# Selective-scan mixer layer followed by a top-2 mixture-of-experts layer

A Trainium2 kernel in raw Bass, and a series of changes to it. Each change is traced through the code, then its result is given.

The kernel runs on five queues ordered by counted semaphores, in two phases over 4096 tokens. `phase1` walks eight chunks of 512 tokens in trips of 64 slots; one trip holds the scan of chunk `loop`, the projections of `loop + 1`, the norm of `loop + 2` and the output work of `loop - 1`. Three PSUM banks `A` pass between TensorE and its readers through `full` and `free`, while `bY` collects the state sum of each chunk's first 128 tokens by way of `hs`. Pool then scatters each routed row of `xf` into `xs_d` by an indirect DMA. `phase2` takes 71 expert tiles of 128 rows through four `xt` slots, adds each result into `sh_d` by an accumulating scatter on the Pool queue, and normalises the sums into the output.

## The inputs

The reference program's inputs, by name, type and shape:

~~~text
L0_attn_x: float32 [4, 1024, 256]
L0_attn_norm_w: float32 [256]
L0_attn_in_proj_w: float32 [256, 1024]
L0_attn_conv_w: float32 [512, 1, 4]
L0_attn_dt_w: float32 [512, 512]
L0_attn_dt_b: float32 [512]
L0_attn_A_log: float32 [512, 16]
L0_attn_B_w: float32 [512, 16]
L0_attn_C_w: float32 [512, 16]
L0_attn_D_skip: float32 [512]
L0_attn_out_proj_w: float32 [512, 256]
L0_ffn_gate_w: float32 [256, 8]
L0_ffn_Wg: float32 [8, 256, 704]
L0_ffn_Wu: float32 [8, 256, 704]
L0_ffn_Wd: float32 [8, 704, 256]
L0_ffn_Sg: float32 [256, 352]
L0_ffn_Su: float32 [256, 352]
L0_ffn_Sd: float32 [352, 256]
~~~

## The kernel

This version passes the check below. Parts that the changes do not touch are left out, as marked.

~~~python
from contextlib import ExitStack
import concourse.bass as bass
from concourse import mybir
F32 = mybir.dt.float32
I32 = mybir.dt.int32
U32 = mybir.dt.uint32
ALU = mybir.AluOpType
ACT = mybir.ActivationFunctionType
AX = mybir.AxisListType
P = 128
DM = 256
DI = 512
NS = 16
TAPS = 4
E = 8
TOPK = 2
FI = 704
SI = 352
NTOK = 4096
CH = 512
NCH = NTOK // CH
J = CH // P
KD = DM // P
ND = DI // P
SLOTS = NS * ND
CAP = NTOK + P
NT = NTOK * TOPK // P + E - 1
RW = DM + 8
TOK, P1, P2, I1 = DM, DM + 1, DM + 2, DM + 3
SPARE = E * CAP
EPS_LN = 1e-5
EPS_RMS = 1e-6
SIT = [(t * P, min(P, SI - t * P)) for t in range((SI + P - 1) // P)]
FIT = [(t * P, min(P, FI - t * P)) for t in range((FI + P - 1) // P)]
NSI = len(SIT)
FH = FI // 2
LOGEXP = "natural_log_exp_and_others"
LEAD = {"xnT0": 61, "xnT1": 62}
PROJ = {"gate0": 0, "gate1": 2, "gate2": 9, "gate3": 11, "inner0": 13, "inner1": 15, "inner2": 17, "inner3": 19,
        "cv0": 21, "cv1": 24, "cv2": 27, "cv3": 30, "bT": 33, "dt0": 36, "bc": 38, "dt1": 40, "dt2": 44, "dt3": 49}
POST = {"y0": 4, "y1": 6, "y2": 7, "y3": 8, "out0": 10, "out1": 16, "xfT0": 47, "xfT1": 48, "logit": 51, "sg0": 52, "sg1": 54, "sg2": 56,
        "su0": 57, "rank": 58, "su1": 59, "su2": 63, "sd0": SLOTS + 3, "sd1": SLOTS + 5}
POST_END = SLOTS + 12
NA, NH, NQ = 2, 2, 3
THIRD = (0, 1, 2, 2)
AHEAD_ACT, AHEAD_POOL, AHEAD_ROW = NA - 1, 3, 12
NR = NB = 4
# ... lines 48 to 54 left out
PLACE = bank_table()
def build(nc, x, norm_w, in_proj_w, conv_w, dt_w, dt_b, A_log, B_w, C_w, D_skip, out_proj_w,
# ... lines 57 to 59 left out
    x1_d = nc.dram_tensor("x1_scratch", (NTOK, DM), F32).ap()
    sh_d = nc.dram_tensor("sum_scratch", (NTOK + P, DM), F32).ap()
    xs_d = nc.dram_tensor("expert_in_scratch", (SPARE + E * P, RW), F32).ap()
    b_d = nc.dram_tensor("b_scratch", (NCH * NS, CH), F32).ap()
    with ExitStack() as top:
        def sem(name):
            return top.enter_context(nc.semaphore(name))
        def sbp(name, shape, dt=F32):
            return top.enter_context(nc.sbuf_tensor(name, shape, dt))
# ... lines 69 to 90 left out
def phase1(nc, sem, x_rows, norm_w, in_proj_w, conv_w, dt_w, dt_b, A_log, B_w, C_w, D_skip,
           out_proj_w, gate_w, Sg, Su, Sd, b_d, x1_d, sh_d, xs_d, ident, base, padi, iota_e, te, tab):
    with ExitStack() as ctx:
        def sb(name, shape, dt=F32):
            return ctx.enter_context(nc.sbuf_tensor(name, shape, dt))
        def bank(name):
            return ctx.enter_context(nc.psum_tensor(name, [P, 512], F32))
# ... lines 98 to 184 left out
        A = [bank(f"A{i}") for i in range(NQ)]
        full = [sem(f"full{i}") for i in range(NQ)]
        free = [sem(f"free{i}") for i in range(NQ)]
        s_w = sem("s_w"); s_w2 = sem("s_w2"); s_c = sem("s_c"); s_id = sem("s_id"); s_cst = sem("s_cst"); s_an = sem("s_an")
        s_x = sem("s_x"); s_p0v = sem("s_p0v"); s_p0r = sem("s_p0r"); s_p0n = sem("s_p0n"); s_xn = sem("s_xn")
        s_ln = sem("s_ln"); s_sil = sem("s_sil"); s_ssil = sem("s_ssil"); s_dt = sem("s_dt"); s_u = sem("s_u")
        s_bb = sem("s_bb"); s_bs = sem("s_bs"); s_bl = [sem(f"s_bl{i}") for i in range(NR)]; s_a = sem("s_a"); s_scan = sem("s_scan")
        s_ht = sem("s_ht"); s_y = sem("s_y"); s_hl = sem("s_hl")
        s_xr = sem("s_xr"); s_o1 = sem("s_o1"); s_o2 = sem("s_o2"); s_o3 = sem("s_o3"); s_x1 = sem("s_x1")
        s_l1 = sem("s_l1"); s_l2 = sem("s_l2"); s_l3 = sem("s_l3"); s_xf = sem("s_xf"); s_x1s = sem("s_x1s")
        s_hd = sem("s_hd"); s_ex = sem("s_ex"); s_ln0 = sem("s_ln0"); s_ln1 = sem("s_ln1"); s_ln2 = sem("s_ln2")
        s_cx = sem("s_cx"); s_nx = sem("s_nx"); s_co = sem("s_co"); s_no = sem("s_no"); s_cl = sem("s_cl"); s_nl = sem("s_nl")
        s_cr = sem("s_cr"); s_cp = sem("s_cp"); s_te = sem("s_te"); s_on = sem("s_on"); s_rt = sem("s_rt"); s_hs = sem("s_hs"); s_ya = sem("s_ya"); s_y0 = sem("s_y0")
        s_m = sem("s_m"); s_e2 = sem("s_e2"); s_pos = sem("s_pos"); s_sc = sem("s_sc"); s_shs = sem("s_shs")
        s_pad = sem("s_pad"); s_padd = sem("s_padd"); s_z = sem("s_z"); s_tk = sem("s_tk")
        def at(name, c):
            return A[PLACE[name, c][0]]
        def fullsem(name, c):
            return full[PLACE[name, c][0]]
        def freesem(name, c):
            return free[PLACE[name, c][0]]
        def room(e, name, c):
            b, n = PLACE[name, c]
            if n > 1:
                e.wait_ge(free[b], n - 1)
        def filled(e, name, c):
            b, n = PLACE[name, c]
            e.wait_ge(full[b], n)
        def emptied(e, name, c):
            b, n = PLACE[name, c]
            e.wait_ge(free[b], n)
        def summed(e, m):
            if m % J:
                e.wait_ge(s_y, (J - 1) * (m // J) + m % J)
            else:
                e.wait_ge(s_hs, m // J + 1)
        def rows_of(d, c):
            return d[c * CH:(c + 1) * CH, :].rearrange("(j p) d -> p j d", p=P)
        def sp_lead(e, k, c):
            if k == 44:
                if c:
                    e.wait_ge(s_xn, J * c)
                e.dma_start(xp[:], rows_of(x_rows, c)).then_inc(s_x, 16)
        def sp_proj(e, k, c):
            if k == 37:
                emptied(e, "bT", c)
                e.dma_start(b_d[c * NS:(c + 1) * NS, :], bT[0:NS, :]).then_inc(s_bs, 16)
# ... lines 232 to 240 left out
        def sp_row(e, c, n):
# ... lines 242 to 244 left out
            if used > 0:
                e.wait_ge(s_bb, used)
            e.dma_start(br[:, n % NR, :], b_d[c * NS + n:c * NS + n + 1, :].broadcast_to([P, CH])).then_inc(s_bl[n % NR], 16)
        def sp_main(e, c, k):
            if k % ND == 0:
# ... lines 250 to 267 left out
        def pe_lead(e, k, c):
            for h in range(KD):
                b = f"xnT{h}"
                if k == LEAD[b]:
                    e.wait_ge(s_xn, J * (c + 1))
                    room(e, b, c)
                    for j in range(J):
                        i = e.transpose(at(b, c)[:, j * P:(j + 1) * P], xn[:, j, h * P:(h + 1) * P], ident[:])
                    i.then_inc(fullsem(b, c), 1)
# ... lines 277 to 326 left out
            if k == PROJ["bc"]:
                room(e, "bc", c)
                emptied(e, "bT", c)
                for j in range(J):
                    i = e.transpose(at("bc", c)[:, j * 2 * NS:(j + 1) * 2 * NS], bT[:, j * P:(j + 1) * P], ident[0:2 * NS, 0:2 * NS])
                i.then_inc(fullsem("bc", c), 1)
        def pe_post(e, k, c):
            par = c % 2
            for d in range(ND):
                b = f"y{d}"
                if k == POST[b]:
                    e.wait_ge(s_y, (J - 1) * NS * (c + 1))
                    e.wait_ge(s_y0, c + 1)
                    room(e, b, c)
                    for j in range(J):
                        i = e.transpose(at(b, c)[:, j * P:(j + 1) * P], yT[par][:, j, d * P:(d + 1) * P], ident[:])
                    i.then_inc(fullsem(b, c), 1)
            for h in range(2):
                b = f"out{h}"
                for q in range(2 * ND):
                    if k == POST[b] + q // 2:
                        if q == 0:
                            room(e, b, c)
                            if h == 0:
                                emptied(e, "y3", c)
                        j, kk = 2 * h + q // ND, q % ND
                        i = e.matmul(at(b, c)[:, (j % 2) * DM:(j % 2 + 1) * DM], xc[par][:, kk, j * P:(j + 1) * P], w_out[:, kk, :],
                                     start=(kk == 0), stop=(kk == ND - 1))
                        if q == 2 * ND - 1:
                            i.then_inc(fullsem(b, c), 1)
            for h in range(KD):
                b = f"xfT{h}"
                if k == POST[b]:
                    e.wait_ge(s_xf, J * (c + 1))
                    room(e, b, c)
                    for j in range(J):
                        i = e.transpose(at(b, c)[:, j * P:(j + 1) * P], xf[:, j, h * P:(h + 1) * P], ident[:])
# ... lines 364 to 419 left out
                summed(e, g - ND - NH)
            for q in range(ND):
                i = e.transpose(bH[g % NH][:, q * P:(q + 1) * P], hh[:, (n - 1) % 2, q, d * P:(d + 1) * P], ident[:])
            i.then_inc(s_ht, 1)
        def pe_add(e, c, k):
            n, d = divmod(k, ND)
            q = c * NS + n - 1
            if d != 2 or q < 0:
                return
            e.wait_ge(s_hs, q + 1)
            if q % NS == 0 and q:
                e.wait_ge(s_y0, q // NS)
            e.matmul(bY[:], ident[:], hs[:, q % 2, :], start=(q % NS == 0), stop=(q % NS == NS - 1)).then_inc(s_ya, 1)
        def act_lead(e, k, c):
            if k == 52:
                e.wait_ge(s_p0v, c + 1)
                e.activation(r0[:], va[:], ACT.Ln).then_inc(s_ln0, 1)
                e.wait_ge(s_ln0, c + 1)
                e.activation(r0[:], r0[:], ACT.Exp, scale=-0.5).then_inc(s_p0r, 1)
            if k == 59:
                e.wait_ge(s_p0n, c + 1)
                if c:
                    filled(e, "xnT1", c - 1)
                for j in range(J):
                    e.activation(xn[:, j, :], xp[:, j, :], ACT.Identity, scale=r0[:, j:j + 1], bias=nmr[:, j:j + 1]).then_inc(s_xn, 1)
            for h in range(KD):
                if k == 62 + h:
                    filled(e, f"xnT{h}", c)
                    e.copy(xnT[:, h, :], at(f"xnT{h}", c)[:]).then_inc(freesem(f"xnT{h}", c), 1)
        def act_proj(e, k, c):
            par = c % 2
            for d in range(ND):
                if k == (2, 4, 11, 13)[d]:
                    filled(e, f"gate{d}", c)
                    if d == 0 and c:
                        emptied(e, f"inner{ND - 1}", c - 1)
                    e.copy(sg[:, d, :], at(f"gate{d}", c)[:]).then_inc(freesem(f"gate{d}", c), 1)
            if k == 13:
                emptied(e, "gate3", c)
                e.activation(sg[:].rearrange("p d t -> p (d t)"), sg[:].rearrange("p d t -> p (d t)"), ACT.Silu).then_inc(s_sil, 1)
                e.preload_act_table_set(LOGEXP)
            for d in range(ND):
                if k == (24, 27, 30, 33)[d]:
                    filled(e, f"cv{d}", c)
                    if c >= 2:
                        filled(e, "out1", c - 2)
                    e.copy(xc[par][:, d, :], at(f"cv{d}", c)[:]).then_inc(freesem(f"cv{d}", c), 1)
            if k == 36:
                filled(e, "bT", c)
                if c:
                    e.wait_ge(s_bs, 16 * c)
                e.copy(bT[:], at("bT", c)[0:2 * NS, :]).then_inc(freesem("bT", c), 1)
            if k == 39:
                filled(e, "bc", c)
                if c >= 2:
                    e.wait_ge(s_y, (J - 1) * NS * (c - 1))
                e.copy(bc[par][:].rearrange("p j s -> p (j s)"), at("bc", c)[:, 0:J * 2 * NS]).then_inc(freesem("bc", c), 1)
            for m in range(ND):
                if k == (40, 44, 48, 53)[m]:
# ... lines 479 to 481 left out
                    e.activation(u[par][:, m, :], at(f"dt{m}", c)[:], ACT.Relu, bias=b_dt[:, m:m + 1])
                    e.activation(dt[par][:, m, :], at(f"dt{m}", c)[:], ACT.Abs, bias=b_dt[:, m:m + 1]).then_inc(freesem(f"dt{m}", c), 1)
                if k == (41, 45, 49, 54)[m]:
                    emptied(e, f"dt{m}", c)
# ... lines 486 to 489 left out
        def act_post(e, k, c):
# ... lines 491 to 517 left out
            for h in range(KD):
                if k == 48 + h:
                    filled(e, f"xfT{h}", c)
                    e.copy(xfT[:, h, :], at(f"xfT{h}", c)[:]).then_inc(freesem(f"xfT{h}", c), 1)
            if k == 58:
                e.wait_ge(s_m, c + 1)
                e.activation(e2[:], dif[:], ACT.Exp).then_inc(s_e2, 1)
            for t, (i0, n) in enumerate(SIT):
                if k == (54, 56, 58)[t]:
                    filled(e, f"sg{t}", c)
                    e.copy(sgs[0:n, t, :], at(f"sg{t}", c)[0:n, :]).then_inc(freesem(f"sg{t}", c), 1)
            if k == 58:
                emptied(e, "sg2", c)
# ... lines 531 to 533 left out
            for h in range(2):
                if k == SLOTS + (5, 7)[h]:
                    filled(e, f"sd{h}", c)
                    e.wait_ge(s_x1, c + 1)
                    e.copy(sh[:, 2 * h:2 * h + 2, :].rearrange("p j d -> p (j d)"), at(f"sd{h}", c)[:]).then_inc(freesem(f"sd{h}", c), 1)
            if k == SLOTS + 7:
                emptied(e, "sd0", c)
# ... lines 541 to 555 left out
        def act_sum(e, c, k):
            n, d = divmod(k, ND)
            q = c * NS + n - 1
            if d or q < 0:
                return
            e.wait_ge(s_ht, J * q + 1)
            if q >= 2:
                e.wait_ge(s_ya, q - 1)
            if n == 1:
                emptied(e, "bc", c)
            cs = q // NS
            e.activation(hs[:, q % 2, :], bH[(c * SLOTS + k) % NH][:], ACT.Identity, scale=bc[cs % 2][:, 0, NS + q % NS:NS + q % NS + 1]).then_inc(s_hs, 1)
        def act_summed(e, c, k):
            if k == 3 and c:
                e.wait_ge(s_ya, NS * c)
                e.copy(yT[(c - 1) % 2][:, 0, :], bY[:]).then_inc(s_y0, 1)
        def dve_lead(e, k, c):
            if k == 48:
                e.wait_ge(s_x, 16 * (c + 1))
                for j in range(J):
                    i = e.bn_stats(st[:, j, :], xp[:, j, :])
                i.then_inc(s_cx, 1)
            if k == 49:
                e.wait_ge(s_cx, 2 * c + 1)
                if c:
                    e.wait_ge(s_p0n, c)
                for j in range(J):
                    i = e.bn_aggr(mv[:, j, :], st[:, j, :])
                i.then_inc(s_cx, 1)
        def dve_proj(e, k, c):
            for d in range(ND):
                if k == (16, 18, 20, 22)[d]:
                    e.wait_ge(s_hd, c + 1)
                    e.wait_ge(s_sil, c + 1)
                    filled(e, f"inner{d}", c)
                    e.tensor_tensor(xin[:, d, TAPS - 1:], sg[:, d, :], at(f"inner{d}", c)[:], ALU.mult).then_inc(freesem(f"inner{d}", c), 1)
        def dve_post(e, k, c):
            par = c % 2
            for d in range(ND):
                if k == POST[f"y{d}"] + 1:
                    filled(e, f"y{d}", c)
                    e.scalar_tensor_tensor(out=xc[par][:, d, :], in0=xc[par][:, d, :], scalar=dskip[:, d:d + 1], in1=at(f"y{d}", c)[:],
                                           op0=ALU.mult, op1=ALU.add).then_inc(freesem(f"y{d}", c), 1)
            for h in range(2):
                if k == (16, 22)[h]:
                    emptied(e, f"out{h}", c)
                    for j in (2 * h, 2 * h + 1):
                        i = e.bn_stats(st2[:, j, :], on[:, j, :])
                    i.then_inc(s_co, 1)
            if k == 23:
                e.wait_ge(s_co, 3 * c + 2)
                if c:
                    e.wait_ge(s_l3, c)
                for j in range(J):
# ... lines 610 to 624 left out
            if k == 53:
# ... lines 626 to 628 left out
                for j in range(J):
                    i = e.max(mx[:, j, :], lg[:, j, :])
                i.then_inc(s_cr, 1)
            if k == 54:
                e.wait_ge(s_cr, 4 * c + 1)
                for j in range(J):
                    i = e.max_index(ix[:, j, :], mx[:, j, :], lg[:, j, :])
                i.then_inc(s_cr, 1)
            if k == 56:
                e.wait_ge(s_cr, 4 * c + 3)
                for kk in range(TOPK):
                    i = e.tensor_tensor(oh[:, kk, :, :], iota_e[:].unsqueeze(1).broadcast_to([P, J, E]),
                                        ixf[:, :, kk:kk + 1].broadcast_to([P, J, E]), ALU.is_equal)
                i.then_inc(s_cr, 1)
            if k == 59:
                filled(e, "rank", c)
                e.tensor_tensor(pos8[:], at("rank", c)[:, 0:J * E].rearrange("p (j e) -> p j e", e=E),
                                base[:].unsqueeze(1).broadcast_to([P, J, E]), ALU.add).then_inc(s_cp, 1)
            if k == 60:
                e.wait_ge(s_cp, 3 * c + 1)
# ... lines 649 to 692 left out
        def table_ends(e):
# ... lines 694 to 699 left out
            e.tensor_tensor(cnt[:], base[:], capf[:], ALU.subtract).then_inc(s_te, 1)
            e.wait_ge(s_te, 2)
            e.tensor_copy(padi[:], padf[:]).then_inc(s_pad, 1)
            e.tensor_scalar(cnti[:], cnt[:], float(P - 1), None, ALU.add).then_inc(s_te, 1)
            e.wait_ge(s_te, 3)
            e.tensor_single_scalar(nti[:], cnti[:], P.bit_length() - 1, ALU.arith_shift_right).then_inc(s_te, 1)
            e.wait_ge(s_te, 4)
            e.tensor_copy(ntf[:], nti[:]).then_inc(s_te, 1)
            e.wait_ge(s_te, 5)
            e.tensor_tensor_scan(cum[:], one8[:], ntf[:], 0.0, ALU.mult, ALU.add).then_inc(s_te, 1)
        def table_tiles(e):
            each = [P, NT + 1, E]
            e.wait_ge(s_te, 6)
            e.tensor_tensor(ge[:], tif[:].unsqueeze(2).broadcast_to(each), cum[:].unsqueeze(1).broadcast_to(each), ALU.is_ge).then_inc(s_te, 1)
            each = [1, NT + 1, E]
            e.wait_ge(s_te, 7)
            e.tensor_reduce(te[:], ge[:], AX.X, ALU.add)
            e.tensor_tensor(gn[:], ge[0:1], ntf[0:1].unsqueeze(1).broadcast_to(each), ALU.mult).then_inc(s_te, 1)
            e.wait_ge(s_te, 8)
            e.tensor_scalar(tab[:, 0, :], te[0:1], float(E - 1), None, ALU.min)
            e.tensor_scalar(tr[:], te[0:1], float(CAP), None, ALU.mult)
            e.tensor_reduce(tp[:], gn[:], AX.X, ALU.add).then_inc(s_te, 1)
            e.wait_ge(s_te, 9)
            e.tensor_tensor(tp[:], tif[0:1], tp[:], ALU.subtract).then_inc(s_te, 1)
            e.wait_ge(s_te, 10)
            e.scalar_tensor_tensor(out=tab[:, 1, :], in0=tp[:], scalar=float(P), in1=tr[:], op0=ALU.mult, op1=ALU.add)
        def pool_lead(e, k, c):
            if k == 50:
                e.wait_ge(s_cx, 2 * c + 2)
                if c:
                    e.wait_ge(s_xn, J * c)
                e.tensor_scalar(va[:], mv[:, :, 1], 1.0 + EPS_RMS, EPS_LN * EPS_RMS, ALU.mult, ALU.add).then_inc(s_p0v, 1)
            if k == 54:
                newton(e, s_p0r, s_nx, s_p0n, c, mv, va, r0, tn, nmr)
        def pool_proj(e, k, c):
# ... lines 735 to 738 left out
                if c % 2:
                    e.tensor_copy(xin[:, :, 0:TAPS - 1], xin[:, :, CH:CH + TAPS - 1]).then_inc(s_hd, 1)
                else:
                    e.memset(xin[:, :, 0:TAPS - 1], 0.0).then_inc(s_hd, 1)
            for m in range(ND):
                if k == (43, 47, 51, 56)[m]:
                    e.wait_ge(s_ln, ND * c + m + 1)
                    e.tensor_tensor(dt[par][:, m, :], dt[par][:, m, :], u[par][:, m, :], ALU.add).then_inc(s_dt, 1)
                if k == (44, 48, 52, 57)[m]:
                    e.wait_ge(s_dt, ND * c + m + 1)
                    emptied(e, f"cv{m}", c)
                    e.tensor_tensor(u[par][:, m, :], dt[par][:, m, :], xc[par][:, m, :], ALU.mult).then_inc(s_u, 1)
        def pool_post(e, k, c):
            if k == 24:
                e.wait_ge(s_co, 3 * c + 3)
                if c:
                    e.wait_ge(s_xf, J * c)
                e.tensor_scalar(va2[:], mv2[:, :, 1], 1.0, EPS_LN, ALU.mult, ALU.add).then_inc(s_o1, 1)
            if k == 28:
                newton(e, s_o2, s_no, s_o3, c, mv2, va2, r2, tn2, nmr2)
            if k == 37:
                e.wait_ge(s_cl, 2 * c + 2)
                e.tensor_scalar(va2[:], mv2[:, :, 1], 1.0, EPS_LN, ALU.mult, ALU.add).then_inc(s_l1, 1)
            if k == 41:
                newton(e, s_l2, s_nl, s_l3, c, mv2, va2, r2, tn2, nmr2)
            if k == 55:
                e.wait_ge(s_cr, 4 * c + 2)
                e.tensor_tensor(dif[:], mx[:, :, 1], mx[:, :, 0], ALU.subtract)
                e.tensor_copy(ixf[:], ix[:, :, 0:TOPK]).then_inc(s_cr, 1)
            if k == 50:
                e.wait_ge(s_xf, J * (c + 1))
                e.iota(xf[:].bitcast(I32)[:, :, TOK], [[P, J]], base=c * CH, channel_multiplier=1).then_inc(s_tk, 1)
            if k == 57:
                e.wait_ge(s_cr, 4 * c + 4)
                e.tensor_tensor(mm_[:, 0:J, :], oh[:, 0, :, :], oh[:, 1, :, :], ALU.add).then_inc(s_m, 1)
            if k == 61:
                e.wait_ge(s_e2, c + 1)
                e.tensor_scalar(e2p[:], e2[:], 1.0, None, ALU.add)
                e.wait_ge(s_cp, 3 * c + 1)
                for kk in range(TOPK):
                    i = e.tensor_tensor(prd[:, kk, :, :], oh[:, kk, :, :], pos8[:], ALU.mult)
                i.then_inc(s_cp, 1)
            if k == SLOTS:
                e.wait_ge(s_cp, 3 * c + 3)
                if c:
                    e.wait_ge(s_sc, 16 * J * TOPK * c)
                e.tensor_copy(posl[:], posf[:]).then_inc(s_pos, 1)
                e.tensor_tensor(xf[:, :, P2], e2[:], xf[:, :, P1], ALU.mult)
                e.tensor_copy(xf[:, :, I1], ixf[:, :, 0]).then_inc(s_rt, 1)
            if k == 33:
                e.wait_ge(s_on, c + 1)
                e.wait_ge(s_xr, 16 * (c + 1))
                e.tensor_tensor(xr[:].rearrange("p j d -> p (j d)"), xr[:].rearrange("p j d -> p (j d)"),
                                on[:].rearrange("p j d -> p (j d)"), ALU.add).then_inc(s_x1, 1)
            for j in range(J):
                if k == SLOTS + 2 + 2 * j:
                    e.wait_ge(s_pos, c + 1)
                    e.wait_ge(s_xf, J * (c + 1))
                    e.wait_ge(s_rt, c + 1)
                    e.wait_ge(s_tk, c + 1)
                    for kk in range(TOPK):
                        e.indirect_dma_start(out=xs_d, out_offset=bass.IndirectOffsetOnAxis(ap=posl[:, j, kk:kk + 1], axis=0),
                                             in_=xf[:, j, :], in_offset=None).then_inc(s_sc, 16)
        def pool_input(e, c, k):
            n, d = divmod(k, ND)
# ... lines 804 to 808 left out
            if g >= NB:
                e.wait_ge(s_scan, g - NB + 1)
            e.tensor_tensor(bb[:, k % NB, :], u[c % 2][:, d, :], br[:, n % NR, :], ALU.mult).then_inc(s_bb, 1)
        def pool_main(e, c, k):
            if k + AHEAD_POOL < SLOTS:
# ... lines 814 to 818 left out
        def pool_last(e, c, n):
            e.wait_ge(s_scan, c * SLOTS + n * ND + ND)
            e.tensor_copy(hl[:, n, :], hh[:, n % 2, :, CH - 1]).then_inc(s_hl, 1)
        block = ctx.enter_context(nc.Block())
        @block.sync
        def _(e):
            e.dma_start(w_in[:], in_proj_w.rearrange("(k p) n -> p k n", p=P)).then_inc(s_w, 16)
            e.dma_start(w_nm[:], norm_w.rearrange("(k p) -> p k", p=P), allow_slow_non_contiguous=True).then_inc(s_w, 16)
            e.dma_start(w_cv[:], conv_w.rearrange("(k p) a t -> p k (a t)", p=P)).then_inc(s_w, 16)
            e.dma_start(w_bc[:, :, 0:NS], B_w.rearrange("(k p) n -> p k n", p=P)).then_inc(s_w, 16)
            e.dma_start(w_bc[:, :, NS:2 * NS], C_w.rearrange("(k p) n -> p k n", p=P)).then_inc(s_w, 16)
            e.dma_start(b_dt[:], dt_b.rearrange("(k p) -> p k", p=P), allow_slow_non_contiguous=True).then_inc(s_w, 16)
            e.dma_start(a_log[:], A_log.rearrange("(k p) n -> p k n", p=P)).then_inc(s_w, 16)
            e.dma_start(dskip[:], D_skip.rearrange("(k p) -> p k", p=P), allow_slow_non_contiguous=True).then_inc(s_w, 16)
            for loop in range(-2, NCH + 2):
                if loop == -1:
                    late_weights(e)
                if loop == 2:
                    spare_rows(e)
                if loop == 0:
                    for n in range(AHEAD_ROW // ND):
                        sp_row(e, 0, n)
                for k in range(SLOTS):
                    if 0 <= loop < NCH:
                        sp_main(e, loop, k)
                    if 0 <= loop + 1 < NCH:
                        sp_proj(e, k, loop + 1)
                    if 0 <= loop - 1 < NCH:
                        sp_post(e, k, loop - 1)
                    if loop + 2 < NCH:
                        sp_lead(e, k, loop + 2)
            e.wait_ge(s_x1s, 16 * NCH)
            e.wait_ge(s_shs, 16 * NCH)
            e.wait_ge(s_z, 16 * (E + 1))
        @block.gpsimd
        def _(e):
            e.memset(ident[:], 0.0).then_inc(s_c, 1)
            e.memset(below[:], 1.0).then_inc(s_c, 1)
            e.memset(ones[:], 1.0).then_inc(s_c, 1)
            e.memset(zro[:], 0.0).then_inc(s_c, 1)
            e.memset(one8[:], 1.0).then_inc(s_c, 1)
            e.memset(mm_[:, J, :], 0.0).then_inc(s_c, 1)
            e.memset(xf[:, :, DM:], 0.0).then_inc(s_c, 1)
            e.iota(iota_i[:], [[1, E]], base=0, channel_multiplier=0).then_inc(s_c, 1)
            e.iota(capi[:], [[CAP, E]], base=0, channel_multiplier=0).then_inc(s_c, 1)
            e.iota(iop[:], [[0, 1]], base=0, channel_multiplier=1).then_inc(s_c, 1)
            e.iota(tii[:], [[1, NT + 1]], base=0, channel_multiplier=0).then_inc(s_c, 1)
            e.wait_ge(s_c, 11)
            e.iota(zro[:].bitcast(I32)[:, TOK:TOK + 1], [[0, 1]], base=NTOK, channel_multiplier=1).then_inc(s_id, 1)
            e.affine_select(out=ident[:], in_=ident[:], compare_op=ALU.not_equal, fill=1.0, base=0, pattern=[[-1, P]], channel_multiplier=1).then_inc(s_id, 1)
            e.affine_select(out=below[:], in_=below[:], compare_op=ALU.is_gt, fill=0.0, base=0, pattern=[[1, P]], channel_multiplier=-1).then_inc(s_id, 1)
            e.wait_ge(s_id, 3)
            e.wait_ge(s_cst, 4)
            for loop in range(-2, NCH + 2):
                if loop == 0:
                    for k in range(AHEAD_POOL):
                        pool_input(e, 0, k)
                for k in range(SLOTS):
                    if 0 <= loop < NCH:
                        pool_main(e, loop, k)
                    if 0 <= loop - 2 and SLOTS + k < POST_END:
                        pool_post(e, SLOTS + k, loop - 2)
                    if 0 <= loop + 1 < NCH:
                        pool_proj(e, k, loop + 1)
                    if 0 <= loop - 1 < NCH:
                        pool_post(e, k, loop - 1)
                    if loop + 2 < NCH:
                        pool_lead(e, k, loop + 2)
                if 0 <= loop < NCH and loop % 2 == 0:
                    pool_last(e, loop, NS - 1)
            e.wait_ge(s_pad, 1)
            for x_ in range(E):
                e.indirect_dma_start(out=xs_d, out_offset=bass.IndirectOffsetOnAxis(ap=padi[:, x_:x_ + 1], axis=0),
                                     in_=zro[:], in_offset=None).then_inc(s_padd, 16)
            e.wait_ge(s_padd, 16 * E)
            e.wait_ge(s_sc, 16 * J * TOPK * NCH)
        @block.scalar
        def _(e):
            e.wait_ge(s_w, 16 * 8)
            e.activation(a_exp[:], a_log[:], ACT.Exp).then_inc(s_an, 1)
            e.wait_ge(s_an, 1)
            e.mul(a_neg[:], a_exp[:], -1.0).then_inc(s_an, 1)
            e.wait_ge(s_an, 2)
            e.preload_act_table_set(LOGEXP)
            for loop in range(-2, NCH + 2):
                if loop == 0:
                    for k in range(AHEAD_ACT):
                        act_decay(e, 0, k)
                for k in range(SLOTS):
                    if 0 <= loop < NCH:
                        act_main(e, loop, k)
                    if 0 <= loop < NCH or loop == NCH and k < ND:
                        act_sum(e, loop, k)
                        act_summed(e, loop, k)
                    if 0 <= loop - 2 and SLOTS + k < POST_END:
                        act_post(e, SLOTS + k, loop - 2)
                    if 0 <= loop + 1 < NCH:
                        act_proj(e, k, loop + 1)
                    if 0 <= loop - 1 < NCH:
                        act_post(e, k, loop - 1)
                    if loop + 2 < NCH:
                        act_lead(e, k, loop + 2)
        @block.tensor
        def _(e):
            e.wait_ge(s_id, 3)
            e.wait_ge(s_cst, 4)
            for loop in range(-2, NCH + 2):
                for k in range(SLOTS):
                    if 0 <= loop < NCH or loop == NCH and k < ND:
                        pe_main(e, loop, k)
                        pe_add(e, loop, k)
                    if 0 <= loop - 2 and SLOTS + k < POST_END:
                        pe_post(e, SLOTS + k, loop - 2)
                    if 0 <= loop + 1 < NCH:
                        if loop == -1 and k == PROJ["bT"]:
                            e.wait_ge(s_w2, 16 * (5 + NSI))
                        pe_proj(e, k, loop + 1)
                    if 0 <= loop - 1 < NCH:
                        pe_post(e, k, loop - 1)
                    if loop + 2 < NCH:
                        pe_lead(e, k, loop + 2)
        @block.vector
        def _(e):
            e.wait_ge(s_c, 11)
            e.wait_ge(s_w, 16 * 8)
            for k in range(KD):
                i = e.tensor_scalar(w_in[:, k, :], w_in[:, k, :], w_nm[:, k:k + 1], None, ALU.mult)
            i.then_inc(s_cst, 1)
            e.tensor_copy(iota_e[:], iota_i[:]).then_inc(s_cst, 1)
            e.tensor_copy(base[:], capi[:]).then_inc(s_cst, 1)
            e.wait_ge(s_id, 3)
            for d in range(ND):
                for k in range(TAPS):
                    i = e.tensor_scalar(w_tap[:, d, k, :], ident[:], w_cv[:, d, k:k + 1], None, ALU.mult)
            i.then_inc(s_cst, 1)
            e.wait_ge(s_cst, 4)
            for loop in range(-2, NCH + 2):
                for k in range(SLOTS):
                    if 0 <= loop < NCH:
                        dve_scan(e, loop, k)
                    if 0 <= loop < NCH or loop == NCH and k < ND:
                        dve_sum(e, loop, k)
                    if 0 <= loop - 2 and SLOTS + k < POST_END:
                        dve_post(e, SLOTS + k, loop - 2)
                    if 0 <= loop + 1 < NCH:
                        dve_proj(e, k, loop + 1)
                    if 0 <= loop - 1 < NCH:
                        dve_post(e, k, loop - 1)
                    if loop + 2 < NCH:
                        dve_lead(e, k, loop + 2)
                    if loop == NCH + 1 and k == 4:
                        table_ends(e)
                    if loop == NCH + 1 and k == 5:
                        table_tiles(e)
def phase2(nc, sem, Wg, Wu, Wd, x1_d, sh_d, xs_d, out_rows, ident, te, tab):
    with ExitStack() as ctx:
        def sb(name, shape, dt=F32):
            return ctx.enter_context(nc.sbuf_tensor(name, shape, dt))
        def bank(name):
            return ctx.enter_context(nc.psum_tensor(name, [P, 512], F32))
        NF = len(FIT)
        NB4 = 4
        NX = 4
        UT = 4
        NU = NTOK // P // UT
# ... lines 984 to 1011 left out
        def pe_expert(e, t):
            return e.value_load(tab[0:1, 0, t:t + 1], min_val=0, max_val=E - 1)
# ... lines 1014 to 1026 left out
        def pe_up(e, t, ex):
            if t:
                e.wait_ge(s_h, t)
            pe_inner(e, ex, t, w_u, bU, s_gu)
# ... lines 1031 to 1066 left out
        def unit_rows(d, u):
            return d[u * UT * P:(u + 1) * UT * P, :].rearrange("(j p) d -> p j d", p=P)
# ... lines 1069 to 1086 left out
        def pool_stats(e, u):
            e.wait_ge(s_st, 2 * u + 2)
            e.tensor_scalar(va[:, u, :], mv[:, u, :, 1], 1.0, EPS_LN, ALU.mult, ALU.add).then_inc(s_va, 1)
            newton(e, s_rr, s_nn, s_nm, u, mv[:, u], va[:, u], rr[:, u], tn, nm[:, u])
        def act_root(e, u):
# ... lines 1092 to 1095 left out
        def act_norm(e, u):
            e.wait_ge(s_nm, u + 1)
            for q in range(UT):
                e.activation(acc[:, u, q, :], acc[:, u, q, :], ACT.Identity, scale=rr[:, u, q:q + 1], bias=nm[:, u, q:q + 1]).then_inc(s_no3, 1)
        block = ctx.enter_context(nc.Block())
        @block.sync
        def _(e):
            n = NF - 1
            for x_ in range(E):
                o = x_ * KD * FI
                e.dma_start(w_g[:, o:o + KD * FI].rearrange("p (k n) -> p k n", k=KD), Wg[x_].rearrange("(k p) n -> p k n", p=P)).then_inc(s_wt, 16)
                e.dma_start(w_u[:, o:o + KD * FI].rearrange("p (k n) -> p k n", k=KD), Wu[x_].rearrange("(k p) n -> p k n", p=P)).then_inc(s_wt, 16)
                o = x_ * NF * DM
                e.dma_start(w_d[:, o:o + n * DM].rearrange("p (k n) -> p k n", k=n), Wd[x_][0:n * P, :].rearrange("(k p) n -> p k n", p=P)).then_inc(s_wt, 16)
                e.dma_start(w_d[0:FI - n * P, o + n * DM:o + NF * DM], Wd[x_][n * P:FI, :]).then_inc(s_wt, 16)
                e.wait_ge(s_wt, 64 * (x_ + 1))
            for u in range(NU):
                e.dma_start(x1s[:, u, :, :], unit_rows(x1_d, u)).then_inc(s_x1u, 16)
            e.wait_ge(s_dn, NT)
            e.wait_ge(s_ys, 16 * NT)
            for u in range(NU):
                e.dma_start(acc[:, u, :, :], unit_rows(sh_d, u)).then_inc(s_acc[u], 16)
            for u in range(NU):
                e.wait_ge(s_o, UT // 2 * (u + 1))
                e.dma_start(unit_rows(out_rows, u), x1s[:, u, :, :]).then_inc(s_out, 16)
            e.wait_ge(s_out, 16 * NU)
        @block.gpsimd
        def _(e):
            for t in range(-1, NT + 1):
                if t + 1 < NT:
                    if t + 1 >= NX:
                        e.wait_ge(s_tx, t + 2 - NX)
                        e.wait_ge(s_gt, t + 2 - NX)
                        e.wait_ge(s_ys, 16 * (t + 2 - NX))
                    row = e.value_load(tab[0:1, 1, t + 1:t + 2], min_val=0, max_val=SPARE + (E - 1) * P)
                    e.dma_start(xt[:, (t + 1) % NX, :], xs_d[bass.ds(row, P), :]).then_inc(s_in[(t + 1) % NX], 16)
                if t >= 1:
                    e.wait_ge(s_in[(t - 1) % NX], 16 * ((t - 1) // NX + 1))
                    e.wait_ge(s_yt, t)
                    if t >= 2:
                        e.wait_ge(s_ys, 16 * (t - 1))
                    e.indirect_dma_start(out=sh_d, out_offset=bass.IndirectOffsetOnAxis(ap=xt[:].bitcast(U32)[:, (t - 1) % NX, TOK:TOK + 1], axis=0),
                                         in_=yt[:, (t - 1) % 2, :], in_offset=None, compute_op=ALU.add).then_inc(s_ys, 16)
            for u in range(NU):
                pool_stats(e, u)
        @block.tensor
        def _(e):
            pe_turn_in(e, 0)
            ex = None
            for t in range(NT + 1):
                last = ex
                if t < NT:
                    ex = pe_expert(e, t)
                    if t:
                        last = pe_expert(e, t - 1)
                    pe_gate(e, t, ex)
                elif t:
                    last = pe_expert(e, t - 1)
                if t:
                    pe_turn_h(e, t - 1)
                if t < NT:
                    pe_up(e, t, ex)
                if t + 1 < NT:
                    pe_turn_in(e, t + 1)
                if t:
                    pe_down(e, t - 1, last)
        @block.scalar
        def _(e):
            for t in range(-1, NT + 1):
                if 0 <= t < NT:
                    e.wait_ge(s_g, t + 1)
                    if t >= 2:
                        e.wait_ge(s_h, t - 1)
                    for f in range(2):
                        i = e.activation(sgm[:, t % 2, f * FH:(f + 1) * FH], bG[f][:, 0:FH], ACT.Silu)
                    i.then_inc(s_si, 1)
                if t >= 1:
                    e.wait_ge(s_th, t)
                    if t >= 3:
                        e.wait_ge(s_dn, t - 2)
                    e.copy(hT[:, (t - 1) % 2, 0:NB4, :].rearrange("p k q -> p (k q)"), bHA[:]).then_inc(s_ka, 1)
                if t + 1 < NT:
                    e.wait_ge(s_tx, t + 2)
                    if t + 1 >= 2:
                        e.wait_ge(s_gu, t)
                    e.copy(xtT[:, (t + 1) % 2, :, :].rearrange("p k q -> p (k q)"), bX[:, 0:KD * P]).then_inc(s_kx, 1)
            e.preload_act_table_set(LOGEXP)
            for u in range(NU + 1):
                if u < NU:
                    act_root(e, u)
                if u:
                    act_norm(e, u - 1)
        @block.vector
        def _(e):
            n = FIT[NF - 1][1]
            e.memset(hT[n:P, :, NF - 1, :], 0.0).then_inc(s_zr, 1)
            e.memset(w_d[n:P, :].rearrange("p (x k m) -> p x k m", x=E, k=NF)[:, :, NF - 1, :], 0.0).then_inc(s_zr, 1)
            for t in range(NT + 1):
                if t < NT:
                    dve_gate(e, t)
                if t:
                    e.wait_ge(s_th, t)
                    if t >= 3:
                        e.wait_ge(s_dn, t - 2)
                    for q in range(NB4, NF):
                        n = FIT[q][1]
                        i = e.tensor_copy(hT[0:n, (t - 1) % 2, q, :], bHB[0:n, (q - NB4) * P:(q - NB4 + 1) * P])
                    i.then_inc(s_kb, 1)
                if t < NT:
                    e.wait_ge(s_si, t + 1)
                    e.wait_ge(s_gu, t + 1)
                    if t >= 2:
                        e.wait_ge(s_th, t - 1)
                    for f in range(2):
                        i = e.tensor_tensor(hm[:, t % 2, f * FH:(f + 1) * FH], sgm[:, t % 2, f * FH:(f + 1) * FH], bU[f][:, 0:FH], ALU.mult)
                    i.then_inc(s_h, 1)
                if t:
                    e.wait_ge(s_dn, t)
                    if t >= 3:
                        e.wait_ge(s_ys, 16 * (t - 2))
                    e.wait_ge(s_gt, t)
                    e.tensor_scalar(yt[:, (t - 1) % 2, :], bD[:, 0:DM], gt[:, (t - 1) % 2:(t - 1) % 2 + 1], None, ALU.mult).then_inc(s_yt, 1)
            for u in range(NU + 2):
                if u < NU:
                    dve_stats(e, u)
                if u >= 2:
                    dve_out(e, u - 2)
_INS = ["L0_attn_x", "L0_attn_norm_w", "L0_attn_in_proj_w", "L0_attn_conv_w", "L0_attn_dt_w", "L0_attn_dt_b",
        "L0_attn_A_log", "L0_attn_B_w", "L0_attn_C_w", "L0_attn_D_skip", "L0_attn_out_proj_w",
        "L0_ffn_gate_w", "L0_ffn_Wg", "L0_ffn_Wu", "L0_ffn_Wd", "L0_ffn_Sg", "L0_ffn_Su", "L0_ffn_Sd"]
def kernel(**inputs):
# ... lines 1227 to 1232 left out
    for name in _INS:
        a = _np.ascontiguousarray(inputs[name])
        arrays[f"in_{name}_dram"] = a
        args.append(nc.dram_tensor(f"in_{name}_dram", a.shape, _mybir.dt.from_np(a.dtype), kind="ExternalInput").ap())
    args.append(nc.dram_tensor("out_0_dram", inputs["L0_attn_x"].shape, _mybir.dt.float32, kind="ExternalOutput").ap())
# ... lines 1238 to 1241 left out
~~~

## The check

Each version is built for the chip and then run in the instruction-level simulator with its race detector on. The run must end, and the outputs must be finite and agree with the reference within bounds. A version can fail by a data race (a PSUM bank conflict among them), a semaphore race, a deadlock, NaN or inf, wrong values, a read of memory that it has not written, or a refusal by the build. The simulator fills memory that was never written with NaN and refuses most reads of bytes that still belong to an earlier tile.

## Change 1, to the kernel above

~~~diff
--- before.py
+++ after.py
@@ -1121,14 +1121,15 @@
             e.wait_ge(s_out, 16 * NU)
         @block.gpsimd
         def _(e):
-            for t in range(-1, NT + 1):
-                if t + 1 < NT:
-                    if t + 1 >= NX:
-                        e.wait_ge(s_tx, t + 2 - NX)
-                        e.wait_ge(s_gt, t + 2 - NX)
-                        e.wait_ge(s_ys, 16 * (t + 2 - NX))
-                    row = e.value_load(tab[0:1, 1, t + 1:t + 2], min_val=0, max_val=SPARE + (E - 1) * P)
-                    e.dma_start(xt[:, (t + 1) % NX, :], xs_d[bass.ds(row, P), :]).then_inc(s_in[(t + 1) % NX], 16)
+            for t in range(-2, NT + 1):
+                n = t + 2
+                if n < NT:
+                    if n >= NX:
+                        e.wait_ge(s_tx, n + 1 - NX)
+                        e.wait_ge(s_gt, n + 1 - NX)
+                        e.wait_ge(s_ys, 16 * (n + 1 - NX))
+                    row = e.value_load(tab[0:1, 1, n:n + 1], min_val=0, max_val=SPARE + (E - 1) * P)
+                    e.dma_start(xt[:, n % NX, :], xs_d[bass.ds(row, P), :]).then_inc(s_in[n % NX], 16)
                 if t >= 1:
                     e.wait_ge(s_in[(t - 1) % NX], 16 * ((t - 1) // NX + 1))
                     e.wait_ge(s_yt, t)
~~~

The change makes the Pool queue of `phase2` issue the load of each expert tile into `xt` one loop iteration earlier, two tiles ahead of `t`. Two things are to be checked: whether the `s_ys` count awaited before each load is reached by scatters already issued on that queue, and whether the `s_tx`, `s_gt` and `s_ys` waits cover every reader of the tile last held in slot `n % NX`.

In iteration `t` the load is of tile `n = t + 2`, and from `n = 4` it waits for `16 * (n + 1 - NX)`, which is 16(t - 1). The scatter of tile `t - 1` stands below the load, so iterations 1 to `t - 1` have issued `t - 1` scatters of 16 each. At `t = 2` the load wants 16 and tile 0's scatter is out; at `t = 68` the last load, `n = 70`, wants 1072 and 67 scatters are out. The wait never needs a later Pool instruction.

Slot `n % NX` last held tile `n - 4`. The counts go one per tile: ACT awaits `s_tx` of `t + 2` for tile `t + 1`, and DVE awaits `s_gt` of `t` for tile `t - 1`. A count of `n - 3` therefore covers tile `n - 4` for the PE transposes and the gate, and 16(n - 3), since each scatter waits for all earlier ones on `s_ys`, covers the scatter that reads its `TOK` column. All three readers are awaited. That scatter had itself waited for `s_yt` of `n - 3`, whose DVE write follows `s_gt` and `s_dn` of `n - 3`, so the `s_tx` and `s_gt` waits close no circle.

Verdict: it passes the check.

Result: the version passed the check.

## Change 2, on top of change 1

~~~diff
--- before.py
+++ after.py
@@ -194,9 +194,10 @@
         s_l1 = sem("s_l1"); s_l2 = sem("s_l2"); s_l3 = sem("s_l3"); s_xf = sem("s_xf"); s_x1s = sem("s_x1s")
         s_hd = sem("s_hd"); s_ex = sem("s_ex"); s_ln0 = sem("s_ln0"); s_ln1 = sem("s_ln1"); s_ln2 = sem("s_ln2")
         s_cx = sem("s_cx"); s_nx = sem("s_nx"); s_co = sem("s_co"); s_no = sem("s_no"); s_cl = sem("s_cl"); s_nl = sem("s_nl")
-        s_cr = sem("s_cr"); s_cp = sem("s_cp"); s_te = sem("s_te"); s_on = sem("s_on"); s_rt = sem("s_rt"); s_hs = sem("s_hs"); s_ya = sem("s_ya"); s_y0 = sem("s_y0")
+        s_cr = sem("s_cr"); s_cp = sem("s_cp"); s_te = sem("s_te"); s_on = sem("s_on"); s_rt = sem("s_rt"); s_hs = sem("s_hs"); s_ya = sem("s_ya"); s_y0 = sem("s_y0"); s_ds = sem("s_ds")
         s_m = sem("s_m"); s_e2 = sem("s_e2"); s_pos = sem("s_pos"); s_sc = sem("s_sc"); s_shs = sem("s_shs")
         s_pad = sem("s_pad"); s_padd = sem("s_padd"); s_z = sem("s_z"); s_tk = sem("s_tk")
+        xds = yT[0][:, 0, :]
         def at(name, c):
             return A[PLACE[name, c][0]]
         def fullsem(name, c):
@@ -336,9 +337,8 @@
                 b = f"y{d}"
                 if k == POST[b]:
                     e.wait_ge(s_y, (J - 1) * NS * (c + 1))
-                    e.wait_ge(s_y0, c + 1)
                     room(e, b, c)
-                    for j in range(J):
+                    for j in range(1, J):
                         i = e.transpose(at(b, c)[:, j * P:(j + 1) * P], yT[par][:, j, d * P:(d + 1) * P], ident[:])
                     i.then_inc(fullsem(b, c), 1)
             for h in range(2):
@@ -348,6 +348,7 @@
                         if q == 0:
                             room(e, b, c)
                             if h == 0:
+                                e.wait_ge(s_y0, c + 1)
                                 emptied(e, "y3", c)
                         j, kk = 2 * h + q // ND, q % ND
                         i = e.matmul(at(b, c)[:, (j % 2) * DM:(j % 2 + 1) * DM], xc[par][:, kk, j * P:(j + 1) * P], w_out[:, kk, :],
@@ -429,7 +430,13 @@
             e.wait_ge(s_hs, q + 1)
             if q % NS == 0 and q:
                 e.wait_ge(s_y0, q // NS)
-            e.matmul(bY[:], ident[:], hs[:, q % 2, :], start=(q % NS == 0), stop=(q % NS == NS - 1)).then_inc(s_ya, 1)
+            if q % NS == 0:
+                e.wait_ge(s_ds, c + 1)
+                e.matmul(bY[:], ident[:], xds, start=True, stop=False)
+            for h in range(ND):
+                i = e.matmul(bY[:, h * P:(h + 1) * P], hs[:, q % 2, h * P:(h + 1) * P], ident[:], start=False, stop=(q % NS == NS - 1 and h == ND - 1),
+                             is_transpose=True)
+            i.then_inc(s_ya, 1)
         def act_lead(e, k, c):
             if k == 52:
                 e.wait_ge(s_p0v, c + 1)
@@ -568,7 +575,7 @@
         def act_summed(e, c, k):
             if k == 3 and c:
                 e.wait_ge(s_ya, NS * c)
-                e.copy(yT[(c - 1) % 2][:, 0, :], bY[:]).then_inc(s_y0, 1)
+                e.copy(xc[(c - 1) % 2][:, :, 0:P], bY[:].rearrange("p (d t) -> p d t", d=ND)).then_inc(s_y0, 1)
         def dve_lead(e, k, c):
             if k == 48:
                 e.wait_ge(s_x, 16 * (c + 1))
@@ -594,7 +601,7 @@
             for d in range(ND):
                 if k == POST[f"y{d}"] + 1:
                     filled(e, f"y{d}", c)
-                    e.scalar_tensor_tensor(out=xc[par][:, d, :], in0=xc[par][:, d, :], scalar=dskip[:, d:d + 1], in1=at(f"y{d}", c)[:],
+                    e.scalar_tensor_tensor(out=xc[par][:, d, P:], in0=xc[par][:, d, P:], scalar=dskip[:, d:d + 1], in1=at(f"y{d}", c)[:, P:],
                                            op0=ALU.mult, op1=ALU.add).then_inc(freesem(f"y{d}", c), 1)
             for h in range(2):
                 if k == (16, 22)[h]:
@@ -748,6 +755,11 @@
                     e.wait_ge(s_dt, ND * c + m + 1)
                     emptied(e, f"cv{m}", c)
                     e.tensor_tensor(u[par][:, m, :], dt[par][:, m, :], xc[par][:, m, :], ALU.mult).then_inc(s_u, 1)
+            if k == 37:
+                emptied(e, f"cv{ND - 1}", c)
+                if c:
+                    e.wait_ge(s_ya, NS * (c - 1) + 1)
+                e.tensor_tensor(xds.rearrange("p (d t) -> p d t", d=ND), xc[par][:, :, 0:P], dskip[:].unsqueeze(2).broadcast_to([P, ND, P]), ALU.mult).then_inc(s_ds, 1)
         def pool_post(e, k, c):
             if k == 24:
                 e.wait_ge(s_co, 3 * c + 3)
~~~

The change seeds `bY` with the skip term `xds`, adds each `hs` by a transposing matmul, and copies `bY` straight into `xc` for each chunk's first 128 tokens. Two things are to be checked: whether the `is_transpose` matmuls with `start=False` add to what `bY` holds, and whether the `s_ya` and `s_ds` waits order each rewrite of `xds` against the matmul that reads it.

The seed `e.matmul(bY[:], ident[:], xds, start=True, stop=False)` writes all 512 fp32 columns, which is the whole bank. The four `is_transpose` matmuls each write 128 of those columns with `start=False`; the dtypes the file names are all 4 bytes wide. The Trainium skill, "PSUM — Partial Sum Buffer", says a matmul without `first_mm` adds where the bit is set, and names as never adding the transpose of 1- or 2-byte elements. The seed sets every bit, so each `hs` block is added, channels on partitions, onto the skip term.

Pool writes `xds` for chunk `c` at `k == 37` of trip `c - 1`, after `s_ya` reaches `NS * (c - 1) + 1`. That count is raised by the first add of chunk `c - 1`, at `k` 6 of the same trip, behind the seed that read the old `xds`; matmuls complete in program order. PE seeds chunk `c` only after `s_ds` reaches `c + 1`, one increment per chunk. Both directions are ordered. `out0` waits for `s_y0`, so it reads the copied sum.

Verdict: it passes the check.

Result: the version passed the check.

## Change 3, to the kernel above

~~~diff
--- before.py
+++ after.py
@@ -568,7 +568,7 @@
         def act_summed(e, c, k):
             if k == 3 and c:
                 e.wait_ge(s_ya, NS * c)
-                e.copy(yT[(c - 1) % 2][:, 0, :], bY[:]).then_inc(s_y0, 1)
+                e.copy(xc[(c - 1) % 2][:, :, 0:P], bY[:].rearrange("p (d t) -> p d t", d=ND)).then_inc(s_y0, 1)
         def dve_lead(e, k, c):
             if k == 48:
                 e.wait_ge(s_x, 16 * (c + 1))
~~~

The change makes `act_summed` copy `bY` into columns `0:P` of `xc` in place of block 0 of `yT`. Two things are to be checked: whether `yT[par][:, 0, :]` has been written when the transposes in `pe_post` read it, and whether `bY` holds channels on partitions and tokens on columns, as `xc` does.

For chunk 0, `pe_post` reaches `POST["y0"]`, slot 4 of trip 1, and transposes blocks 0 to 3 of `yT[0]`. The `s_y` count it awaits is `(J - 1) * NS`, three blocks per state, and `summed` sends the block with `m % J` zero to `s_hs`: block 0 travels through `hs` into `bY`. The replaced copy was the step that brought `bY` into `yT[(c - 1) % 2][:, 0, :]`. The new copy still raises `s_y0`, so the wait passes, and the first transpose reads a block that still has the NaN fill. It lands in columns 0 to 127 of the `A` bank used for `y0`, which DVE then reads whole.

`act_sum` scales `bH` by a per-partition value of `bc`, one per token, and `ident` as `lhsT` leaves that layout alone, so `bY` has tokens on partitions. `xc` has channels there, as `dskip[:, d:d + 1]` shows. The copy thus also puts transposed numbers into `xc`. Those are finite and could show only when outputs are compared; the NaN arises in the first `y0` bank, long before.

Verdict: it produces NaN or inf.

Result: the version produced NaN or inf.

~~~text
NonfiniteError: A2 has 16384 nan elements, 25%
~~~

## Change 4, to the kernel above

~~~diff
--- before.py
+++ after.py
@@ -863,7 +863,7 @@
             e.iota(capi[:], [[CAP, E]], base=0, channel_multiplier=0).then_inc(s_c, 1)
             e.iota(iop[:], [[0, 1]], base=0, channel_multiplier=1).then_inc(s_c, 1)
             e.iota(tii[:], [[1, NT + 1]], base=0, channel_multiplier=0).then_inc(s_c, 1)
-            e.wait_ge(s_c, 11)
+            e.wait_ge(s_c, 10)
             e.iota(zro[:].bitcast(I32)[:, TOK:TOK + 1], [[0, 1]], base=NTOK, channel_multiplier=1).then_inc(s_id, 1)
             e.affine_select(out=ident[:], in_=ident[:], compare_op=ALU.not_equal, fill=1.0, base=0, pattern=[[-1, P]], channel_multiplier=1).then_inc(s_id, 1)
             e.affine_select(out=below[:], in_=below[:], compare_op=ALU.is_gt, fill=0.0, base=0, pattern=[[1, P]], channel_multiplier=-1).then_inc(s_id, 1)
@@ -939,7 +939,7 @@
                         pe_lead(e, k, loop + 2)
         @block.vector
         def _(e):
-            e.wait_ge(s_c, 11)
+            e.wait_ge(s_c, 10)
             e.wait_ge(s_w, 16 * 8)
             for k in range(KD):
                 i = e.tensor_scalar(w_in[:, k, :], w_in[:, k, :], w_nm[:, k:k + 1], None, ALU.mult)
~~~

The change lowers the `s_c` count awaited on the Pool and Vector queues from 11 to 10, while Pool still makes eleven increments. Two things are to be checked: whether Pool's `iota` into `tii` is ordered before every read of `tii`, and whether a count of 10 guarantees that `ident`, `below`, `zro`, `iota_i` and `capi` have been written when they are read.

Pool's increments of `s_c` are seven memsets, `ident`, `below`, `ones`, `zro`, `one8`, `mm_` and `xf`, then four iotas, `iota_i`, `capi`, `iop` and `tii`. The `tii` iota is the eleventh, so a count of 10 does not cover it. Before `e.wait_ge(s_id, 3)` the Vector queue reads only `w_in`, `w_nm`, `iota_i` and `capi`. The three `s_id` increments come from Pool instructions issued after the `tii` iota. The Trainium skill, "GPSIMD Engine Reference", says a core starts an instruction once its share of the one before is done, and that completion needs all eight cores. So `s_id` at 3 implies `tii` is written, and Vector's later reads are behind that wait.

By the same rule Pool's completions come in program order, so a count of 10 means exactly the first ten writes are done. `ident`, `below` and `zro` are the first, second and fourth, and `iota_i` and `capi` the eighth and ninth. Pool's `affine_select` and `zro` iota, and Vector's two `tensor_copy` calls, therefore work on finished data.

Verdict: it passes the check.

Result: the version passed the check.

## Change 5, on top of change 2

~~~diff
--- before.py
+++ after.py
@@ -601,7 +601,7 @@
             for d in range(ND):
                 if k == POST[f"y{d}"] + 1:
                     filled(e, f"y{d}", c)
-                    e.scalar_tensor_tensor(out=xc[par][:, d, P:], in0=xc[par][:, d, P:], scalar=dskip[:, d:d + 1], in1=at(f"y{d}", c)[:, P:],
+                    e.scalar_tensor_tensor(out=xc[par][:, d, :], in0=xc[par][:, d, :], scalar=dskip[:, d:d + 1], in1=at(f"y{d}", c)[:],
                                            op0=ALU.mult, op1=ALU.add).then_inc(freesem(f"y{d}", c), 1)
             for h in range(2):
                 if k == (16, 22)[h]:
~~~

The change makes the `scalar_tensor_tensor` in `dve_post` cover all columns of `xc` and of the `y{d}` bank again. Two things are to be checked: whether `xc[par][:, d, 0:P]` holds the finished sum from `bY` when the `out{h}` matmuls read it, and whether DVE's access to those columns is ordered against `act_summed`'s copy into them.

In the version it starts from, the transposes run over `range(1, J)`, so columns 0 to 127 of a `y{d}` bank keep an earlier tenant's data. Columns `0:P` of `xc` get their finished sum, skip term included, from `act_summed`'s copy of `bY`. The widened operation applied after that copy scales the sum by `dskip` once more and adds the old bank contents, so the finished sum does not survive.

DVE's only wait here is `filled(e, f"y{d}", c)`. PE raises it after `s_y` and `room`; the `s_y0` wait sits in the `out0` branch, at slot 10, behind the transposes at slots 4 to 8. Take chunk 7, handled in trip 8, which is `NCH`. ACT copies into `xc[1][:, :, 0:P]` at slot 3. `dve_scan` is not called in this trip and `pe_add` ends at slot 3. The count of 384 on `s_y` comes from the three other blocks, and for `y0` `room` counts the release of `su1`'s bank by DVE; neither stands for this copy. DVE's read of `xc[1]` is unordered against ACT's write, a race that does not depend on the output comparison.

Verdict: it fails with a data race.

Result: the version failed with a data race.

~~~text
RaceCondition: Single-core race (core 0)
READ(xc1) without proper synchronization with prior op WRITE(xc1) which is Activation instruction #1109, but this READ is only synchronized with Activation instructions through #1108.
Prior Instruction I-5146 : ACT TensorCopy wait:S[s_ya]>=128 out=[dt.float32@xc1_set:[[2048, 128], [512, 4], [1, 128]]] in=[dt.float32@bY_set:[[512, 128], [1, 512]]]  update:S[s_y0]++1
[cut]
~~~
